# Later slots for the second row group's layer-norm work, an earlier weight-magnitude pass, and an activation-table warm-up on the scalar engine

A Trainium2 kernel in raw Bass, reviewed for correctness before it was run.

## The reference

~~~python
import numpy as np
import jax
import jax.numpy as jnp
def _softmax(x, axis=-1):
    return jax.nn.softmax(x, axis=axis)
def _gelu(x):
    return jax.nn.gelu(x, approximate=True)
def _silu(x):
    return jax.nn.silu(x)
def _sigmoid(x):
    return jax.nn.sigmoid(x)
def _layernorm(x, axis=-1, eps=1e-05):
    m = jnp.mean(x, axis=axis, keepdims=True)
    v = jnp.var(x, axis=axis, keepdims=True)
    return (x - m) / jnp.sqrt(v + eps)
def _scatter_add(tgt, idx, src, axis=0):
    return tgt.at[idx].add(src)
def _segment_sum(src, seg, n):
    return jax.ops.segment_sum(src, seg, n)
kernel_name = 'mk_prb_d1_jaxref_r4_40b166'
def setup_inputs(seed: int=0):
    np.random.seed(seed)
    _w = jnp.asarray
    def _L0_attn_setup():
        import jax, jax.numpy as jnp
        import numpy as np
        import math
        FACTOR = 1
        key = jax.random.key(seed)
        x = jax.random.normal(key, (8, 128, 1024), dtype=jnp.float32)
        return {'x': x}
    _L0_attn_in = _L0_attn_setup()
    def _L0_ffn_setup():
        import jax, jax.numpy as jnp
        import numpy as np
        _TRIPLES = [(1, 2, 3), (1, 4, 5), (1, 7, 6), (2, 4, 6), (2, 5, 7), (3, 4, 7), (3, 6, 5)]
        def _oct_struct():
            S = np.zeros((8, 8, 8), np.float32)
            S[0, 0, 0] = 1.0
            for i in range(1, 8):
                S[0, i, i] = 1.0
                S[i, 0, i] = 1.0
                S[i, i, 0] = -1.0
            for a, b, c in _TRIPLES:
                for x, y, z in ((a, b, c), (b, c, a), (c, a, b)):
                    S[x, y, z] = 1.0
                    S[y, x, z] = -1.0
            return jnp.asarray(S)
        S_OCT = _oct_struct()
        N_EMBD = 1024
        HIDDEN = 2732
        def ternary_dequant(W):
            scale = jnp.mean(jnp.abs(W))
            Wq = scale * jnp.clip(jnp.round(W / scale), -1.0, 1.0)
            return W + jax.lax.stop_gradient(Wq - W)
        def oct_ternary_linear(xp, W):
            Wq = ternary_dequant(W)
            M = jnp.einsum('jik,jod->koid', S_OCT, Wq)
            return jnp.einsum('...id,koid->...ko', xp, M)
        key = jax.random.key(seed)
        k1, k2, k3, k4 = jax.random.split(key, 4)
        B, T = (2, 512)
        d8, h8 = (N_EMBD // 8, HIDDEN // 8)
        std_in = 1.0 / np.sqrt(N_EMBD)
        std_h = 1.0 / np.sqrt(HIDDEN)
        return {'x': jax.random.normal(k1, (B, T, N_EMBD), jnp.float32), 'w_gate': jax.random.normal(k2, (8, h8, d8), jnp.float32) * std_in, 'w_up': jax.random.normal(k3, (8, h8, d8), jnp.float32) * std_in, 'w_down': jax.random.normal(k4, (8, d8, h8), jnp.float32) * std_h}
    _L0_ffn_in = _L0_ffn_setup()
    _d = {'L0_attn_x': _L0_attn_in['x'], 'L0_ffn_w_gate': _L0_ffn_in['w_gate'], 'L0_ffn_w_up': _L0_ffn_in['w_up'], 'L0_ffn_w_down': _L0_ffn_in['w_down']}
    _x0 = _d['L0_attn_x']
    _d['L0_attn_x'] = jax.random.normal(jax.random.fold_in(jax.random.key(seed), 1), (1, 2048, 1024), dtype=_x0.dtype)
    del _x0
    return _d
def reference(L0_attn_x, L0_ffn_w_gate, L0_ffn_w_up, L0_ffn_w_down):
    def _L0_attn_ref(x):
        import jax, jax.numpy as jnp
        import numpy as np
        import math
        FACTOR = 1
        B, C, L = x.shape
        xh = x[:, None]
        f = jnp.fft.rfft(xh, axis=-1)
        corr = jnp.fft.irfft(f * jnp.conj(f), n=L, axis=-1)
        top_k = int(FACTOR * math.log(L))
        weights, delay = jax.lax.top_k(corr, top_k)
        tmp_corr = jax.nn.softmax(weights, axis=-1)
        init_index = jnp.arange(L)
        idx = (init_index[None, None, None, None, :] + delay[..., None]) % L
        pattern = jnp.take_along_axis(xh[:, :, :, None, :], idx, axis=-1)
        delays_agg = jnp.sum(pattern * tmp_corr[..., None], axis=-2)
        return delays_agg[:, 0]
    def _L0_ffn_ref(x, w_gate, w_up, w_down):
        import jax, jax.numpy as jnp
        import numpy as np
        _TRIPLES = [(1, 2, 3), (1, 4, 5), (1, 7, 6), (2, 4, 6), (2, 5, 7), (3, 4, 7), (3, 6, 5)]
        def _oct_struct():
            S = np.zeros((8, 8, 8), np.float32)
            S[0, 0, 0] = 1.0
            for i in range(1, 8):
                S[0, i, i] = 1.0
                S[i, 0, i] = 1.0
                S[i, i, 0] = -1.0
            for a, b, c in _TRIPLES:
                for x, y, z in ((a, b, c), (b, c, a), (c, a, b)):
                    S[x, y, z] = 1.0
                    S[y, x, z] = -1.0
            return jnp.asarray(S)
        S_OCT = _oct_struct()
        N_EMBD = 1024
        HIDDEN = 2732
        def ternary_dequant(W):
            scale = jnp.mean(jnp.abs(W))
            Wq = scale * jnp.clip(jnp.round(W / scale), -1.0, 1.0)
            return W + jax.lax.stop_gradient(Wq - W)
        def oct_ternary_linear(xp, W):
            Wq = ternary_dequant(W)
            M = jnp.einsum('jik,jod->koid', S_OCT, Wq)
            return jnp.einsum('...id,koid->...ko', xp, M)
        B, T, D = x.shape
        xp = x.reshape(B, T, 8, D // 8)
        gate = oct_ternary_linear(xp, w_gate).reshape(B, T, -1)
        up = oct_ternary_linear(xp, w_up).reshape(B, T, -1)
        h = jax.nn.silu(gate) * up
        hp = h.reshape(B, T, 8, h.shape[-1] // 8)
        out = oct_ternary_linear(hp, w_down).reshape(B, T, D)
        return out
    x = L0_attn_x
    xn = _layernorm(x, axis=-1)
    x = x + _L0_attn_ref(xn) + _L0_ffn_ref(xn, L0_ffn_w_gate, L0_ffn_w_up, L0_ffn_w_down)
    return x
_drawn_inputs = setup_inputs
def setup_inputs(seed=0):
    import zlib
    import numpy as np
    out = dict(_drawn_inputs(seed))
    spreads = {}
    factors = {}
    for name, (base, spread) in spreads.items():
        noise = np.random.default_rng([zlib.crc32(name.encode()), seed]).standard_normal(out[name].shape)
        drawn = base * np.exp(spread * noise) if base else spread * noise
        out[name] = jnp.asarray(drawn.astype(out[name].dtype))
    for name, factor in factors.items():
        out[name] = (out[name] * factor).astype(out[name].dtype)
    return out
~~~

## The kernel before

This version passed the check below.

Parts that the change does not touch are left out, as marked.

~~~python
def octonion_ffn_attention_kernel(nc, x, w_gate, w_up, w_down, dft, lag, out):
    import concourse.bass as bass
    from concourse import mybir
    from contextlib import ExitStack
    F32, F16, I32 = mybir.dt.float32, mybir.dt.float16, mybir.dt.int32
    ALU, ACT, AX = mybir.AluOpType, mybir.ActivationFunctionType, mybir.AxisListType
    P = 128
    ROWS, D = x.shape
    NJ, HB, DB = w_gate.shape
    NC = 3
    CH = -(-HB // NC)
    WIDE = tuple(len(range(c, HB, NC)) for c in range(NC))
    T = 256
    NT = T // P
    G = ROWS // T
    NTILE = ROWS // P
    N_W = NJ * HB * DB
    EPS = 1e-5
    XS = 512.0
    HS = 2.0 ** -7
    POWER = 1.0 / 4096.0
    MARGIN = 112.0
    LAG_SCALE = 16.0
    NL = lag.shape[2]
    NQ = dft.shape[1]
    TOP = 6
    STEPS = 35
    UP_SPECTRAL = (((0, 0, 10), (0, 11, 12), (1, 1, 13), (1, 10, 11), (2, 4, 8), (2, 15, 14), (3, 5, 15), (3, 14, 9)),
                   ((0, 6, 12), (0, 7, 8), (1, 12, 13), (1, 13, 9), (2, 2, 14), (2, 3, 10), (3, 8, 15), (3, 9, 11)))
    UP_TERMS = (((0, 18, 1), (0, 19, 5), (1, 20, 3), (1, 23, 6), (2, 16, 2), (2, 21, 4), (3, 17, 7), (3, 22, 0)),
                ((0, 19, 1), (0, 20, 6), (1, 18, 4), (1, 23, 2), (2, 21, 0), (2, 22, 5), (3, 16, 7), (3, 17, 3)))
    DOWN_SPECTRAL = (((0, 2, 9), (0, 9, 13), (1, 3, 12), (1, 8, 8), (2, 6, 11), (2, 13, 15), (3, 7, 14), (3, 12, 10)),
                     ((0, 0, 15), (0, 11, 8), (1, 1, 9), (1, 10, 14), (2, 4, 13), (2, 15, 10), (3, 5, 11), (3, 14, 12)))
    DOWN_TERMS = (((0, 20, 2), (0, 23, 7), (1, 16, 1), (1, 17, 5), (2, 18, 3), (2, 21, 4), (3, 19, 6), (3, 22, 0)),
                  ((0, 21, 2), (0, 24, 4), (1, 19, 0), (1, 20, 7), (2, 22, 5), (2, 23, 1), (3, 18, 6), (3, 25, 3)))
    UP_EIGHTS = ((16, 0, 1, 1), (17, 1, 3, -1), (20, 4, 2, 1), (22, 6, 2, -1))
    DOWN_EIGHTS = ((16, 0, 4, 1), (20, 4, 2, -1), (22, 6, 2, 1), (24, 0, 2, -1))
    NS, NSD = 24, 26
    units = [("T", 0, 0), ("S", 0), ("X", 0, 0), ("X", 0, 1), ("T", 1, 0), ("S", 1)]
    units += [("G", 0, 0, 0), ("G", 0, 0, 1), ("U", 0, 0, 0), ("U", 0, 0, 1), ("T", 0, 1), ("T", 1, 1), ("F", 0)]
    units += [("G", 0, 1, 0), ("U", 0, 1, 0), ("G", 0, 1, 1), ("U", 0, 1, 1), ("T", 0, 2), ("T", 1, 2)]
    units += [("X", 1, 0), ("S", 2), ("X", 1, 1)]
    units += [("G", 0, 2, 0), ("U", 0, 2, 0), ("G", 0, 2, 1), ("U", 0, 2, 1), ("F", 1), ("T", 2, 0), ("T", 2, 1), ("T", 2, 2)]
    for g in range(1, G):
        for c in range(NC):
            units += [("G", g, c, 0), ("U", g, c, 0), ("G", g, c, 1), ("U", g, c, 1)]
            if c < 2:
                units += [("N", g - 1, c)]
                if g < G - 1:
                    units += [("X", g + 1, c)]
            elif g < G - 1:
                units += [("F", g + 1)]
        if g == G - 1:
            units += [("R",)]
    units += [("-", i) for i in range(4)] + [("N", G - 1, 0), ("N", G - 1, 1)]
    N = len(units)
    place = {u: n for n, u in enumerate(units)}
    def rank(kinds):
        return {u: i for i, u in enumerate(u for u in units if u[0] in kinds)}
    prod_no = rank("GUN")
    quad_no = rank("GUNX")
    x_no, f_no, t_no, s_no = rank("X"), rank("F"), rank("T"), rank("S")
    g_no, u_no, n_no = rank("G"), rank("U"), rank("N")
    LAST = len(u_no) - 1
    halves, free_after = {}, {}
    spare = [(i, None) for i in range(8)]
    for u in units:
        if u[0] == "G" and u[3] == 0:
            two = sorted(spare[:2])
            spare = spare[2:]
            halves[u[1:3]] = tuple(i for i, _ in two)
            free_after[u[1:3]] = [n for _, n in two if n]
        if u[0] == "N":
            spare += [(halves[u[1], c][u[2]], u) for c in range(NC)]
    sum_at, var_at, rstd_at, norm_at, dot_at = {}, {}, {}, {}, {}
    for g in range(2, G):
        a, b = g - 2, g - 1
        sum_at[place["U", a, 2, 0]], sum_at[place["G", a, 2, 1]] = (g, 0), (g, 1)
        var_at[place["U", a, 2, 1]], var_at[place["F", b]] = (g, 0), (g, 1)
        rstd_at[u_no["U", a, 2, 1]] = g
        norm_at[place["G", b, 0, 1]], norm_at[place["U", b, 0, 1]] = (g, 0), (g, 1)
        dot_at[place["N", b - 1, 0]], dot_at[place["X", g, 0]] = (g, 0), (g, 1)
    dot_at[place["T", 1, 0]], dot_at[place["S", 1]] = (0, 0), (0, 1)
    sum_at[place["G", 0, 0, 0]], sum_at[place["G", 0, 0, 1]] = (1, 0), (1, 1)
    var_at[place["U", 0, 0, 0]], var_at[place["U", 0, 0, 1]] = (1, 0), (1, 1)
    rstd_at[1] = 1
    norm_at[place["U", 0, 1, 0]], norm_at[place["G", 0, 1, 1]] = (1, 0), (1, 1)
    dot_at[place["T", 0, 2]], dot_at[place["T", 1, 2]] = (1, 0), (1, 1)
    bound_at = place["N", G - 2, 1]
    ctx = ExitStack()
    with ctx:
        def sb(name, shape, dt):
            return ctx.enter_context(nc.sbuf_tensor(name, shape, dt))
        def sem(name):
            return ctx.enter_context(nc.semaphore(name))
        wg = sb("wg", [P, NC, NS, P], F16)
        wu = sb("wu", [P, NC, NS, P], F16)
        wd = sb("wd", [CH, NSD, NC, DB], F16)
        xop = sb("xop", [P, 2, 2 * NJ, 2, T], F16)
        hop = sb("hop", [P, 8, 2 * NJ, 2, P], F16)
        hx = sb("hx", [P, 4, 4, T], F32)
        hs = sb("hs", [CH, 8, T], F32)
        pk = sb("pk", [P, 2, 2, T], F32)
        bd = sb("bd", [P, 2, 2, T], F32)
        xr = sb("xr", [P, NT, D], F32)
        zx = sb("zx", [P, NT, D], F32)
        junk = sb("junk", [P, D], F16)
        dj = sb("dj", [P, D // 2], F16)
        fold1 = sb("fold1", [P, T], F16)
        pw = sb("pw", [P, NQ, T], F16)
        dft_sb = sb("dft_sb", [P, NQ, NQ * P], F16)
        lag_sb = sb("lag_sb", [P, NQ, NL], F16)
        ident = sb("ident", [P, P], F32)
        ones = sb("ones", [P, P], F32)
        few = sb("few", [P, 24], F32)
        asum = few[:, 0:6].rearrange("p (m i) -> p m i", i=2)
        tot, thr = few[:, 6:9], few[:, 9:12]
        gsc, ngsc, hsc, nhsc, osc, nosc, fs = [few[:, i:i + 1] for i in range(12, 19)]
        sm = sb("sm", [P, NTILE], F32)
        nm = sb("nm", [P, NTILE], F32)
        vr = sb("vr", [P, NTILE], F32)
        r0 = sb("r0", [P, NT], F32)
        rr = sb("rr", [P, NT], F32)
        rs = sb("rs", [P, NTILE], F32)
        nmrs = sb("nmrs", [P, NTILE], F32)
        onep = sb("onep", [P, NTILE], F32)
        mh = sb("mh", [P, NT], F32)
        dmin = sb("dmin", [P, NTILE], F32)
        dots = sb("dots", [P, NTILE], F32)
        hb = sm
        flag = sb("flag", [P, 1], I32)
        raw = hop[:, :, :, :, :].rearrange("p a f l t -> p (a f l t)").bitcast(F32)
        stage = [raw[:, 7168:7168 + NJ * NC * DB], raw[:, 10240:10240 + NJ * NC * DB], raw[:, 13312:13312 + NJ * HB]]
        up_stage = [stage[m].rearrange("p (j c d) -> p j c d", j=NJ, c=NC) for m in range(2)]
        down_stage = stage[2].rearrange("p (j h) -> p j h", j=NJ)
        small = zx[:, :, :].rearrange("p t d -> p (t d)").bitcast(F16)
        wt = [small[:, 1024 * i:1024 * (i + 1)].rearrange("p (j d) -> p j d", j=NJ) for i in range(2)]
        tt = [small[:, 2048 + 1024 * i:3072 + 1024 * i].rearrange("p (k v d) -> p k v d", k=4, v=2) for i in range(2)]
        abs_junk = hx[:, :, :, :].rearrange("p a i t -> p (a i t)").bitcast(F16)
        slow = raw
        slow_x = slow[:, 0:D]
        slow_out = slow[:, D:2 * D]
        slow_corr = slow[:, 2 * D:3 * D]
        slow_w = slow[:, 3 * D:4 * D]
        slow_xx = slow[:, 4 * D:6 * D]
        slow_acc = slow[:, 6 * D:7 * D]
        slow_junk = slow[:, 7 * D:8 * D]
        slow_mask = slow[:, 8 * D:9 * D]
        slow_top = slow[:, 9 * D:9 * D + 8]
        slow_neg = slow[:, 9 * D + 8:9 * D + 9]
        slow_st = slow[:, 9 * D + 16:9 * D + 32]
        acc = ctx.enter_context(nc.psum_tensor("acc", [P, 4, 2, 512], F32))
        def bank_pair(n, rows=P):
            return acc[0:rows, n % 4, :, :]
        x_in = [sem(f"x_in{t}") for t in range(NT)]; zx_in = [sem(f"zx_in{t}") for t in range(NT)]
        w_in = [sem(f"w_in{m}") for m in range(3)]; tab_in = sem("tab_in"); out_st = sem("out_st")
        const_done = sem("const_done"); pchain = sem("pchain"); zeroed = sem("zeroed"); row_zero = sem("row_zero"); padded = sem("padded")
        abs_done = [sem(f"abs_done{m}") for m in range(3)]
        total_mm = sem("total_mm"); total_read = sem("total_read"); thr_done = [sem(f"thr_done{m}") for m in range(3)]
        wt_mm = sem("wt_mm"); sign_done = sem("sign_done"); tern_done = sem("tern_done"); pairs_done = sem("pairs_done")
        slots_done = sem("slots_done"); eights_done = sem("eights_done"); scales_done = sem("scales_done")
        x_mm = sem("x_mm"); spec_mm = sem("spec_mm"); term_mm = sem("term_mm"); dft_mm = sem("dft_mm"); lag_mm = sem("lag_mm"); flag_mm = sem("flag_mm")
        copied = sem("copied"); l1_done = sem("l1_done"); y_done = sem("y_done")
        xhi_done = sem("xhi_done"); xhs_done = sem("xhs_done"); xlo_done = sem("xlo_done"); x_ready = sem("x_ready"); fold_done = sem("fold_done")
        silu_done = sem("silu_done"); h_done = sem("h_done"); hhi_done = sem("hhi_done"); h_free = sem("h_free")
        hpair_done = sem("hpair_done"); hs_done = sem("hs_done"); hhs_done = sem("hhs_done"); h_ready = sem("h_ready")
        sum_done = sem("sum_done"); mean_done = sem("mean_done"); var_done = sem("var_done");
        newton = sem("newton"); ln_done = sem("ln_done"); norm_done = sem("norm_done"); dot_done = sem("dot_done")
        power_done = sem("power_done"); bound_done = sem("bound_done"); z_done = sem("z_done"); tail_pair = sem("tail_pair"); tail_sum = sem("tail_sum"); tail_ready = sem("tail_ready"); out_done = sem("out_done")
        chain = sem("chain"); flag_sum = sem("flag_sum"); flag_done = sem("flag_done"); dve_tick = sem("dve_tick")
        s_sem = {n: sem("slow_" + n) for n in ("x_in", "ex_in", "dve", "act", "st", "ob")}
        s_lag = sem("slow_lag"); s_add = sem("slow_add")
        x_rows = x.rearrange("(n p) d -> n p d", p=P)
        out_rows = out.rearrange("(n p) d -> n p d", p=P)
        block = ctx.enter_context(nc.Block())
        def half_of(c_halves, first, level):
            a, b = c_halves
            return hop[0:CH, a:b + 1:b - a, first:first + 4, level, :]
        def by_tile(a):
            return a.rearrange("p i (b t) -> p b i t", t=P)
        @block.sync
        def _(sp):
            for t in range(NT):
# ... lines 184 to 218 left out
        def _(pe):
# ... lines 220 to 259 left out
                seen = set()
                for c in range(NC):
                    if which == 0:
                        pe.wait_ge(h_ready, min(u_no["U", g, c, 1] + 1, LAST))
                        if u_no["U", g, c, 1] == LAST:
                            pe.wait_ge(tail_ready, 1)
                    for Y in range(2):
                        for i, (s, slot, form) in enumerate(table[Y]):
                            for level in range(2):
                                last = nc.tensor.matmul(acc[:, n % 4, Y, P * s:P * (s + 1)], hop[0:WIDE[c], halves[g, c][t], form, level, :],
                                                        wd[0:WIDE[c], slot, c, :], start=which == 0 and Y not in seen,
                                                        stop=c == NC - 1 and i == 7 and level == 1, skip_group_check=which == 1)
                                seen.add(Y)
                last.then_inc(spec_mm if which == 0 else term_mm, 1)
            for n in range(N + 2):
                if n < N:
                    u = units[n]
                    kind = u[0]
                    if n >= 4:
                        bank_free(units[n - 4])
                    if kind in "GU":
                        if u[3] == 0 and u[1] == 0:
                            pe.wait_ge(slots_done, t_no["T", "GU".index(kind), u[2]] + 1)
                            pe.wait_ge(eights_done, t_no["T", "GU".index(kind), u[2]] + 1)
                        if u == ("G", 0, 0, 0):
                            pe.wait_ge(padded, 2)
                        if kind == "G" and u[2:] == (0, 0):
                            pe.wait_ge(x_ready, 2 * u[1] + 2)
                        gate_up(n, u, 0)
                    elif kind == "N":
                        if u == ("N", 0, 0):
                            pe.wait_ge(slots_done, len(t_no))
                            pe.wait_ge(eights_done, len(t_no))
                        down(n, u, 0)
                    elif kind == "X":
                        pe.wait_ge(norm_done, NT * u[1] + NT)
                        for i in range(4):
                            for t in range(NT):
                                j = 2 * i + u[2]
                                last = nc.tensor.transpose(acc[:, n % 4, i // 2, T * (i % 2) + P * t:T * (i % 2) + P * (t + 1)],
                                                           xr[:, t, DB * j:DB * (j + 1)], ident[:, :])
                        last.then_inc(x_mm, 1)
                    elif kind == "F":
                        if u[1] == 0:
                            pe.wait_ge(tab_in, 32)
                        pe.wait_ge(fold_done, u[1] + 1)
                        pe.wait_ge(xhs_done, x_no["X", u[1], 0] + 1)
                        for m in range(NQ):
                            for q in range(NQ):
                                fold = xop[:, u[1] % 2, 9, 0, :] if q == 0 else fold1[:, :]
                                last = nc.tensor.matmul(acc[:, n % 4, 0, T * m:T * (m + 1)], dft_sb[:, q, P * m:P * (m + 1)], fold,
                                                        start=m == 0 and q == 0, stop=m == NQ - 1 and q == NQ - 1)
                        last.then_inc(dft_mm, 1)
                    elif kind == "T":
                        _, m, c = u
                        if c == 0:
                            pe.wait_ge(w_in[m], 64 if m < 2 else 16)
                        for j in range(NJ):
                            if m < 2:
                                src, rows, cols = up_stage[m][0:WIDE[c], j, c, :], P, WIDE[c]
                            else:
                                src, rows, cols = down_stage[:, j, c:c + NC * (WIDE[c] - 1) + 1:NC], WIDE[c], DB
                            last = nc.tensor.transpose(acc[0:rows, n % 4, j // 4, P * (j % 4):P * (j % 4) + cols], src,
                                                       ident[0:src.shape[0], 0:src.shape[0]])
                        last.then_inc(wt_mm, 1)
                    elif kind == "S":
                        pe.wait_ge(abs_done[u[1]], 2 if u[1] == 0 else 1)
                        nc.tensor.matmul(acc[:, n % 4, 0, 0:2], ones[:, :], asum[:, u[1], :], start=True, stop=True).then_inc(total_mm, 1)
                    elif kind == "R":
                        pe.wait_ge(flag_sum, 1)
                        nc.tensor.matmul(acc[:, n % 4, 0, 0:1], ones[:, :], fs[:, :], start=True, stop=True).then_inc(flag_mm, 1)
                if n >= 2:
                    u = units[n - 2]
                    if u[0] in "GU":
                        pe.wait_ge(y_done, 4 * quad_no[u] + 4)
                        gate_up(n - 2, u, 1)
                    elif u[0] == "N":
                        pe.wait_ge(y_done, 4 * quad_no[u] + 4)
                        down(n - 2, u, 1)
                    elif u[0] == "F":
                        pe.wait_ge(power_done, f_no[u] + 1)
                        for t in range(NT):
                            for m in range(NQ):
                                last = nc.tensor.matmul(acc[:, (n - 2) % 4, 1, NL * t:NL * (t + 1)], pw[:, m, P * t:P * (t + 1)], lag_sb[:, m, :],
                                                        start=t == 0 and m == 0, stop=t == NT - 1 and m == NQ - 1)
                        last.then_inc(lag_mm, 1)
        @block.scalar
        def _(act):
            for lo, hi in ((0, 96), (96, 112), (112, 113)):
                if lo == 96:
                    act.wait_ge(row_zero, 1)
                act.dma_start(stage[0][lo:hi, :].rearrange("p (j e) -> p j e", j=NJ),
                              w_gate[:, NC * lo:NC * hi, :].rearrange("j (p c) d -> p j (c d)", c=NC)).then_inc(w_in[0], 16)
            act.dma_start(stage[0][113:114, :].rearrange("p (j e) -> p j e", j=NJ)[:, :, 0:2 * DB],
                          w_gate[:, NC * 113:HB, :].rearrange("j (p c) d -> p j (c d)", c=2)).then_inc(w_in[0], 16)
            def row_sum(g, t):
                k = NT * g + t
                act.wait_ge(x_in[t], 16 * (g + 1))
                if k:
                    act.wait_ge(sum_done, k)
                if g:
                    act.wait_ge(var_done, NT * g)
                nc.scalar.activation(junk[:, :], xr[:, t, :], ACT.Copy, accum_out=sm[:, k:k + 1]).then_inc(sum_done, 1)
                if t == NT - 1:
                    act.wait_ge(sum_done, k + 1)
                    nc.scalar.activation(nm[:, NT * g:NT * g + NT], sm[:, NT * g:NT * g + NT], ACT.Copy, scale=-1.0 / D).then_inc(mean_done, 1)
            def row_var(g, t):
                k = NT * g + t
                act.wait_ge(mean_done, g + 1)
                act.wait_ge(sum_done, NT * g + NT)
                if k:
                    act.wait_ge(var_done, k)
                nc.scalar.activation(junk[:, :], xr[:, t, :], ACT.Square, bias=nm[:, k:k + 1], accum_out=vr[:, k:k + 1]).then_inc(var_done, 1)
            def normalise(g, t):
                k = NT * g + t
                act.wait_ge(ln_done, g + 1)
                nc.scalar.activation(xr[:, t, :], xr[:, t, :], ACT.Identity, bias=nmrs[:, k:k + 1], scale=rs[:, k:k + 1]).then_inc(norm_done, 1)
            def absolute(m):
                act.wait_ge(w_in[m], 64 if m < 2 else 16)
                act.wait_ge(zeroed, 1)
                whole = NJ * NC * DB
                if m == 0:
                    nc.scalar.activation(abs_junk[0:CH, whole // 2:whole], stage[0][0:CH, whole // 2:whole], ACT.Abs, accum_out=asum[0:CH, 0, 1:2]).then_inc(abs_done[0], 1)
                elif m == 1:
                    act.wait_ge(abs_done[0], 2)
                    nc.scalar.activation(abs_junk[0:CH, 0:whole], stage[1][0:CH, :], ACT.Abs, accum_out=asum[0:CH, 1, 0:1]).then_inc(abs_done[1], 1)
                else:
                    act.wait_ge(abs_done[1], 1)
                    nc.scalar.activation(abs_junk[:, 0:NJ * HB], stage[2], ACT.Abs, accum_out=asum[:, 2, 0:1]).then_inc(abs_done[2], 1)
            def signs(n, u):
                _, m, c = u
                k = t_no[u]
                rows, cols = (P, WIDE[c]) if m < 2 else (WIDE[c], DB)
                act.wait_ge(wt_mm, k + 1)
                act.wait_ge(thr_done[m], 1)
                if k >= 2:
                    act.wait_ge(pairs_done, k - 1)
                    act.wait_ge(eights_done, k - 1)
                for b in range(2):
                    nc.scalar.activation(wt[k % 2][0:rows, 4 * b:4 * b + 4, 0:cols],
                                         acc[0:rows, n % 4, b, :].rearrange("p (j d) -> p j d", j=4)[:, :, 0:cols],
                                         ACT.Sign, bias=thr[0:rows, m:m + 1]).then_inc(sign_done, 1)
            def eights(u):
                _, m, c = u
                k = t_no[u]
                act.wait_ge(tern_done, 2 * k + 2)
                for slot, j, count, sign in UP_EIGHTS if m < 2 else DOWN_EIGHTS:
                    if m < 2:
                        dst = (wg, wu)[m][:, c, slot:slot + count, 0:WIDE[c]]
                        src = wt[k % 2][:, j:j + count, 0:WIDE[c]]
                    else:
                        dst = wd[0:WIDE[c], slot:slot + count, c, :]
                        src = wt[k % 2][0:WIDE[c], j:j + count, :]
                    last = nc.scalar.activation(dst, src, ACT.Copy, scale=8.0 * sign)
                last.then_inc(eights_done, 1)
            for n in range(N + 8):
                if 3 <= n < N + 3 and units[n - 3][0] == "U":
                    u = units[n - 3]
                    _, g, c, Y = u
                    m = u_no[u]
                    act.wait_ge(h_done, m + 1)
                    for v in free_after[g, c]:
                        act.wait_ge(term_mm, prod_no[v] + 1)
                    nc.scalar.activation(half_of(halves[g, c], 4 * Y, 0), by_tile(hx[0:CH, m % 4, :, :]), ACT.Copy).then_inc(hhi_done, 1)
                if n >= 6 and n - 6 < N and units[n - 6][0] == "U":
                    u = units[n - 6]
                    _, g, c, Y = u
                    m = u_no[u]
                    if m < LAST:
                        act.wait_ge(hs_done, 2 * m + 2)
                        sums = hs[:, 0:4, :]
                    else:
                        act.wait_ge(tail_sum, 1)
                        sums = pk[0:CH, :, :, :].rearrange("p a b t -> p (a b) t")
                    nc.scalar.activation(half_of(halves[g, c], NJ + 4 * Y, 0), by_tile(sums), ACT.Copy).then_inc(hhs_done, 1)
                if n < N:
                    u = units[n]
                    kind = u[0]
                    if u == ("T", 0, 0):
                        row_sum(0, 0)
                        row_sum(0, 1)
                        row_var(0, 0)
                        row_var(0, 1)
                        absolute(0)
                        normalise(0, 0)
                    if kind in "GUNX":
                        q = quad_no[u]
                        if q >= 2:
                            act.wait_ge(l1_done, 4 * q - 4)
                        pair = bank_pair(n)
                        if kind == "X":
                            act.wait_ge(x_mm, x_no[u] + 1)
                            nc.scalar.activation(pk[:, q % 2, :, :], pair[:, :, T:2 * T], ACT.Copy, scale=XS).then_inc(copied, 1)
                            nc.scalar.activation(xop[:, u[1] % 2, 4 * u[2]:4 * u[2] + 4, 0, :], pair.rearrange("p b (i t) -> p (b i) t", t=T),
                                                 ACT.Copy, scale=XS).then_inc(xhi_done, 1)
                        else:
                            act.wait_ge(spec_mm, prod_no[u] + 1)
                            if kind == "N":
                                nc.scalar.activation(pk[:, q % 2, :, :].rearrange("p y (i t) -> p y i t", t=P),
                                                     pair.rearrange("p y (s t) -> p y s t", t=P)[:, :, 1::2, :], ACT.Copy).then_inc(copied, 1)
                            else:
                                nc.scalar.activation(pk[0:CH, q % 2, :, :], pair[0:CH, :, T:2 * T], ACT.Copy).then_inc(copied, 1)
                    if kind == "F":
                        act.wait_ge(dft_mm, f_no[u] + 1)
                        nc.scalar.activation(pw[:, :, :].rearrange("p m t -> p (m t)"), acc[:, n % 4, 0, :], ACT.Square, scale=POWER).then_inc(power_done, 1)
                    if u == ("T", 1, 0):
                        absolute(1)
                    if u == ("G", 0, 0, 1):
                        absolute(2)
                if 2 <= n < N + 2 and units[n - 2][0] == "G":
                    u = units[n - 2]
                    m = g_no[u]
                    pair = bank_pair(n - 2, CH)
                    act.wait_ge(term_mm, prod_no[u] + 1)
                    if m >= 4:
                        act.wait_ge(h_free, m - 3)
                    if m == 0:
                        act.wait_ge(scales_done, 1)
                        act.wait_ge(abs_done[2], 1)
                    four = pair.rearrange("p b (i t) -> p (b i) t", t=T)
                    if u[3] == 0:
                        nc.scalar.activation(hx[0:CH, m % 4, 0:3, :], four[:, 0:3, :], ACT.Silu, scale=gsc[0:CH, :])
                        nc.scalar.activation(hx[0:CH, m % 4, 3, :], four[:, 3, :], ACT.Silu, scale=ngsc[0:CH, :]).then_inc(silu_done, 1)
                    else:
                        nc.scalar.activation(hx[0:CH, m % 4, :, :], four, ACT.Silu, scale=gsc[0:CH, :]).then_inc(silu_done, 1)
                if 1 <= n <= N:
                    u = units[n - 1]
                    if u[0] == "X":
                        act.wait_ge(y_done, 4 * quad_no[u] + 4)
                        nc.scalar.activation(xop[:, u[1] % 2, NJ + 4 * u[2]:NJ + 4 * u[2] + 4, 0, :],
                                             bank_pair(n - 1).rearrange("p b (i t) -> p (b i) t", t=T), ACT.Copy).then_inc(xhs_done, 1)
                    if u[0] == "T":
                        signs(n - 1, u)
                        eights(u)
                    if u[0] == "N":
                        _, g, t = u
                        k = NT * g + t
                        act.wait_ge(zx_in[t], 16 * (g + 1))
                        nc.scalar.activation(zx[:, t, :], zx[:, t, :], ACT.Identity, bias=nmrs[:, k:k + 1], scale=onep[:, k:k + 1]).then_inc(z_done, 1)
                if n in sum_at:
                    row_sum(*sum_at[n])
                if n in var_at:
                    row_var(*var_at[n])
                if n in norm_at:
                    normalise(*norm_at[n])
            act.wait_ge(flag_done, 1)
            rows_left = act.value_load(flag[0:1, 0:1])
            with act.If(rows_left > 0):
                act.wait_ge(out_st, 16 * NTILE)
                with act.Fori(0, NTILE) as n:
                    act.dma_start(slow_x[:, :], x[bass.ds(P * n, P), :]).then_inc(s_sem["x_in"], 16)
                    act.dma_start(slow_out[:, :], out[bass.ds(P * n, P), :]).then_inc(s_sem["x_in"], 16)
                    act.wait_ge(s_sem["ex_in"], n + 1)
                    nc.scalar.activation(slow_w[:, :], slow_corr[:, :], ACT.Exp, bias=slow_neg[:, :]).then_inc(s_sem["act"], 1)
                    act.wait_ge(s_sem["ob"], n + 1)
                    act.dma_start(out[bass.ds(P * n, P), :], slow_out[:, :]).then_inc(s_sem["st"], 16)
                    act.wait_ge(s_sem["st"], 16 * n + 16)
                    act.nop()
            act.nop()
        @block.vector
        def _(dve):
            count = [0]
            def link(ins):
                count[0] += 1
                ins.then_inc(chain, 1)
                dve.wait_ge(chain, count[0])
            nc.vector.memset(asum[:, :, :], 0.0).then_inc(zeroed, 1)
            for wm in (wg, wu):
                nc.vector.memset(wm[:, :, :, WIDE[2]:P], 0.0).then_inc(padded, 1)
            dve.wait_ge(padded, 2)
            dve.wait_ge(zeroed, 1)
            def thresholds(n, m):
                dve.wait_ge(total_mm, m + 1)
                nc.vector.tensor_reduce(tot[:, m:m + 1], acc[:, n % 4, 0, 0:2], AX.X, ALU.add).then_inc(total_read, 1)
                dve.wait_ge(total_read, m + 1)
                nc.vector.tensor_scalar_mul(thr[:, m:m + 1], tot[:, m:m + 1], 0.5 / N_W).then_inc(thr_done[m], 1)
                dve.wait_ge(thr_done[m], 1)
            def up_scales():
                nc.vector.tensor_scalar_mul(gsc[:, :], thr[:, 0:1], 0.5 / XS)
                nc.vector.tensor_scalar_mul(ngsc[:, :], thr[:, 0:1], -0.5 / XS)
                link(nc.vector.reciprocal(hsc[:, :], thr[:, 0:1]))
                link(nc.vector.tensor_scalar_mul(nhsc[:, :], hsc[:, :], -HS / (8.0 * XS)))
                nc.vector.tensor_scalar_mul(hsc[:, :], hsc[:, :], HS / (8.0 * XS)).then_inc(scales_done, 1)
                dve.wait_ge(scales_done, 1)
            def out_scales():
                link(nc.vector.tensor_scalar(osc[:, :], thr[:, 0:1], thr[:, 1:2], 2.0 / HS, ALU.mult, ALU.mult))
                link(nc.vector.tensor_tensor(osc[:, :], osc[:, :], thr[:, 2:3], ALU.mult))
                link(nc.vector.tensor_scalar_mul(nosc[:, :], osc[:, :], -1.0))
            def weight_slots(n, u):
                _, m, c = u
                k = t_no[u]
                rows, cols = (P, WIDE[c]) if m < 2 else (WIDE[c], DB)
                val = wt[k % 2][0:rows, :, 0:cols]
                for b in range(2):
                    dve.wait_ge(sign_done, 2 * k + b + 1)
                    if k >= 2 and b == 0:
                        dve.wait_ge(eights_done, k - 1)
                    nc.vector.scalar_tensor_tensor(val[:, 4 * b:4 * b + 4, :],
                                                   acc[0:rows, n % 4, b, :].rearrange("p (j d) -> p j d", j=4)[:, :, 0:cols],
                                                   thr[0:rows, m:m + 1], val[:, 4 * b:4 * b + 4, :], ALU.is_gt, ALU.min).then_inc(tern_done, 1)
                dve.wait_ge(tern_done, 2 * k + 2)
                two = val.rearrange("p (b i v) d -> p b i v d", b=2, i=2)
                s = tt[k % 2][0:rows, :, :, 0:cols]
# ... lines 563 to 683 left out
            for n in range(N + 2):
# ... lines 685 to 691 left out
                if u == ("T", 0, 0):
                    dve.wait_ge(w_in[0], 64)
                    half = NJ * NC * DB // 2
                    nc.vector.tensor_reduce(asum[0:CH, 0, 0:1], stage[0][0:CH, 0:half], AX.X, ALU.add, apply_absolute_value=True).then_inc(abs_done[0], 1)
                    dve.wait_ge(ln_done, 1)
                    nc.vector.tensor_scalar(xr[:, 1, :], xr[:, 1, :], nm[:, 1:2], rs[:, 1:2], ALU.add, ALU.mult).then_inc(norm_done, 1)
# ... lines 698 to 733 left out
                if 1 <= n <= N:
# ... lines 735 to 740 left out
                    if v[0] == "T":
                        weight_slots(n - 1, v)
                if n in dot_at:
                    dot(*dot_at[n])
                if n == bound_at:
                    bound()
# ... lines 747 to 802 left out
        def _(pool):
# ... lines 804 to 833 left out
            for u, m in u_no.items():
                if m == LAST:
                    break
                _, g, c, Y = u
                if m in rstd_at:
                    rstd(rstd_at[m])
                h = hx[0:CH, m % 4, :, :]
                pool.wait_ge(h_done, m + 1)
# ... lines 842 to 855 left out
def kernel(L0_attn_x, L0_ffn_w_gate, L0_ffn_w_up, L0_ffn_w_down):
# ... lines 857 to 860 left out
    L, P = 1024, 128
# ... lines 862 to 879 left out
    args = [nc.dram_tensor(n, a.shape, _mybir.dt.from_np(a.dtype), kind="ExternalInput").ap() for n, a in arrays.items()]
    out = nc.dram_tensor("out_y", (2048, L), _mybir.dt.float32, kind="ExternalOutput").ap()
# ... lines 882 to 885 left out
~~~

## The change

The change shortens the start of the kernel. The row sums, variances, normalisation and dot products of row group 1 move a few units later, so that the scalar and vector engines serve the first gate and up products sooner, and the absolute sum of `w_down` moves one unit earlier. A one-column `Silu` on already zeroed data is issued while the first loads are in flight. It is meant to bring in the activation table before real work arrives.

~~~diff
--- before.py
+++ after.py
@@ -80,13 +80,13 @@
         rstd_at[u_no["U", a, 2, 1]] = g
         norm_at[place["G", b, 0, 1]], norm_at[place["U", b, 0, 1]] = (g, 0), (g, 1)
         dot_at[place["N", b - 1, 0]], dot_at[place["X", g, 0]] = (g, 0), (g, 1)
     dot_at[place["T", 1, 0]], dot_at[place["S", 1]] = (0, 0), (0, 1)
-    sum_at[place["G", 0, 0, 0]], sum_at[place["G", 0, 0, 1]] = (1, 0), (1, 1)
-    var_at[place["U", 0, 0, 0]], var_at[place["U", 0, 0, 1]] = (1, 0), (1, 1)
-    rstd_at[1] = 1
-    norm_at[place["U", 0, 1, 0]], norm_at[place["G", 0, 1, 1]] = (1, 0), (1, 1)
-    dot_at[place["T", 0, 2]], dot_at[place["T", 1, 2]] = (1, 0), (1, 1)
+    sum_at[place["U", 0, 0, 1]], sum_at[place["T", 0, 1]] = (1, 0), (1, 1)
+    var_at[place["T", 1, 1]], var_at[place["F", 0]] = (1, 0), (1, 1)
+    rstd_at[2] = 1
+    norm_at[place["U", 0, 1, 1]], norm_at[place["T", 0, 2]] = (1, 0), (1, 1)
+    dot_at[place["X", 1, 0]], dot_at[place["S", 2]] = (1, 0), (1, 1)
     bound_at = place["N", G - 2, 1]
     ctx = ExitStack()
     with ctx:
         def sb(name, shape, dt):
@@ -351,8 +351,10 @@
                 act.dma_start(stage[0][lo:hi, :].rearrange("p (j e) -> p j e", j=NJ),
                               w_gate[:, NC * lo:NC * hi, :].rearrange("j (p c) d -> p j (c d)", c=NC)).then_inc(w_in[0], 16)
             act.dma_start(stage[0][113:114, :].rearrange("p (j e) -> p j e", j=NJ)[:, :, 0:2 * DB],
                           w_gate[:, NC * 113:HB, :].rearrange("j (p c) d -> p j (c d)", c=2)).then_inc(w_in[0], 16)
+            act.wait_ge(zeroed, 1)
+            nc.scalar.activation(junk[:, 0:1], asum[:, 0, 0:1], ACT.Silu)
             def row_sum(g, t):
                 k = NT * g + t
                 act.wait_ge(x_in[t], 16 * (g + 1))
                 if k:
@@ -463,9 +465,9 @@
                         act.wait_ge(dft_mm, f_no[u] + 1)
                         nc.scalar.activation(pw[:, :, :].rearrange("p m t -> p (m t)"), acc[:, n % 4, 0, :], ACT.Square, scale=POWER).then_inc(power_done, 1)
                     if u == ("T", 1, 0):
                         absolute(1)
-                    if u == ("G", 0, 0, 1):
+                    if u == ("G", 0, 0, 0):
                         absolute(2)
                 if 2 <= n < N + 2 and units[n - 2][0] == "G":
                     u = units[n - 2]
                     m = g_no[u]
~~~

## The check

The check is the build for the chip, then a run in the instruction-level simulator with its race detector on. The run must end, and the outputs must be finite and agree with the reference within bounds. The ways it can end:

A. it passes
B. a data race: two accesses to the same memory (SBUF, PSUM or DRAM) that nothing orders, a PSUM bank conflict among them
C. a semaphore race: a wait that different increments can meet, or an increment or clear that is not ordered with a wait and can change what the wait sees
D. deadlock or hang: instructions wait on each other for ever, whether the build finds the cycle, the simulator stops, or the run times out
E. NaN or inf turns up in an output or on the way
F. wrong values: finite, but they differ from the reference by more than the check allows
G. a read of memory that was never written or still holds another tile's data, or an access out of bounds
H. the build refuses the kernel: no space, an operand or instruction that the hardware rules do not allow, or a check of the builder such as low-precision accumulation
I. the chip stops the program with an error

## The review, before the run

**Moved group-1 work.** The unit order is U001 = 9, T01 = 10, T11 = 11, F0 = 12, U010 = 14, U011 = 16, T02 = 17, X10 = 19, S2 = 20.
- Row sums now run at 9 and 10, variances at 11 and 12, normalisation at 16 and 17, and dots at 19 and 20. The order sum, variance, rstd, normalise, X is kept.
- `rstd_at[2] = 1` puts Pool's rstd after m = 0 and 1. In the lines shown, those wait for `h_done` 1 and 2, from units 8 and 9. ACT reaches var at 12 without needing m = 2, and its first wait on `hs_done` for m = 2 comes at n = 20. No cycle is visible.
- PE's X10 waits for `norm_done` 4, which ACT produces at 16 and 17, before it needs X10. The dots keep their order. ACT's next use of `xr`, `row_sum(2, 0)` at unit 23, still comes after them and waits on `x_in`.

**`absolute(2)` at G000 (n = 6).** It waits for `w_in[2]` and `abs_done[1]`, the latter from n = 4. It overwrites `abs_junk`, which is `hx`. The first Silu into `hx` comes at n = 8 and waits for `abs_done[2]`. Safe.

**The warm-up instruction deserves the least trust:** `nc.scalar.activation(junk[:, 0:1], asum[:, 0, 0:1], ACT.Silu)`. It carries no `then_inc`.
- *Its input.* `act.wait_ge(zeroed, 1)` orders it after the memset of `asum`, so the read is initialised, and Silu of 0 is finite.
- *Read against the next write.* At unit 0 DVE runs `tensor_reduce(asum[0:CH, 0, 0:1], ...)`, which writes the same column on partitions 0..113. Its visible wait is `dve.wait_ge(w_in[0], 64)`; before that DVE has waited only on its own `padded` and `zeroed`.
  - The four `w_in[0]` DMAs are issued by ACT before the warm-up, so their completion says nothing about it.
  - `dve.wait_ge(ln_done, 1)`, which would carry ACT's later progress, comes after the reduce.
  - So ACT's read and DVE's write of `asum[:, 0, 0]` have no happens-before edge. In time the DMA probably makes it benign, but a detector that follows semaphores sees an unordered pair.
- *Its output.* `row_sum(0, 0)` writes all of `junk`, including column 0. With k = 0 it skips `act.wait_ge(sum_done, k)` and waits only for `x_in[0]`.
  - Elsewhere same-engine reuse of `junk` is always fenced: `sum_done` k, `var_done` k, `sum_done` NT*g + NT in `row_var`, and `var_done` NT*g in `row_sum`. `abs_junk` gets the same care with `abs_done[0]` at 2.
  - This is a second unordered pair, write after write on ACT, if the detector does not take issue order as completion order.

In the old version the first ACT access to `asum` was `absolute(0)`, which writes column 1, not column 0. The column-0 conflict is therefore new. The unshown lines just ahead of the unit-0 reduce could hold a wait on an ACT semaphore, but nothing visible at unit 0 would call for one.

**Other checks.**
- Semaphore counts: the warm-up adds no increment, and the moved calls keep their number and order, so totals match the waits.
- PSUM: the moved work uses SBUF only, so bank use does not change.
- Shapes: [128, 1] fp32 to fp16 in SBUF is legal.
- Numerics: values are unchanged, since `junk` is never read as a result.

A repair would read and write a private scratch column. Alternatively, the warm-up could increment a semaphore that both the DVE reduce and `row_sum(0, 0)` wait on.

Chances: A 10%, B 83%, C 1%, D 3%, E 0.5%, F 1%, G 0.5%, H 1%, I 0%.

Forecast: B

## The result

The version failed with a data race.

~~~text
RaceCondition: Single-core race (core 0)
WRITE(junk) without proper synchronization with prior op WRITE(junk) which is Activation instruction #5, but this WRITE is only synchronized with Activation instructions through #0.
Prior Instruction I-6959 : ACT Activation wait:S[zeroed]>=1 out=[dt.float16@junk_set:[[1024, 128], [1, 1]]] in=[dt.float32@few_set:[[24, 128], [1, 1]], 0, 1, 0] func=ActivationFunctionType.Silu 
Current Instruction I-6961 : ACT Activation wait:S[x_in0]>=16 out=[dt.float16@junk_set:[[1024, 128], [1, 1024]], dt.float32@sm_set:[[16, 128], [1, 1]]] in=[dt.float32@xr_set:[[2048, 128], [1, 1024]], 0, 1, 0] func=ActivationFunctionType.Copy  update:S[sum_done]++1
~~~

## The repair

A later version passed the same check. Against the failing version:

~~~diff
--- before.py
+++ after.py
@@ -148,19 +148,19 @@
         slow_mask = slow[:, 8 * D:9 * D]
         slow_top = slow[:, 9 * D:9 * D + 8]
         slow_neg = slow[:, 9 * D + 8:9 * D + 9]
         slow_st = slow[:, 9 * D + 16:9 * D + 32]
         acc = ctx.enter_context(nc.psum_tensor("acc", [P, 4, 2, 512], F32))
         def bank_pair(n, rows=P):
             return acc[0:rows, n % 4, :, :]
         x_in = [sem(f"x_in{t}") for t in range(NT)]; zx_in = [sem(f"zx_in{t}") for t in range(NT)]
         w_in = [sem(f"w_in{m}") for m in range(3)]; tab_in = sem("tab_in"); out_st = sem("out_st")
-        const_done = sem("const_done"); pchain = sem("pchain"); zeroed = sem("zeroed"); row_zero = sem("row_zero"); padded = sem("padded")
+        const_done = sem("const_done"); pchain = sem("pchain"); zeroed = sem("zeroed"); row_zero = sem("row_zero"); padded = sem("padded"); table_in = sem("table_in")
         abs_done = [sem(f"abs_done{m}") for m in range(3)]
         total_mm = sem("total_mm"); total_read = sem("total_read"); thr_done = [sem(f"thr_done{m}") for m in range(3)]
         wt_mm = sem("wt_mm"); sign_done = sem("sign_done"); tern_done = sem("tern_done"); pairs_done = sem("pairs_done")
         slots_done = sem("slots_done"); eights_done = sem("eights_done"); scales_done = sem("scales_done")
         x_mm = sem("x_mm"); spec_mm = sem("spec_mm"); term_mm = sem("term_mm"); dft_mm = sem("dft_mm"); lag_mm = sem("lag_mm"); flag_mm = sem("flag_mm")
         copied = sem("copied"); l1_done = sem("l1_done"); y_done = sem("y_done")
         xhi_done = sem("xhi_done"); xhs_done = sem("xhs_done"); xlo_done = sem("xlo_done"); x_ready = sem("x_ready"); fold_done = sem("fold_done")
         silu_done = sem("silu_done"); h_done = sem("h_done"); hhi_done = sem("hhi_done"); h_free = sem("h_free")
         hpair_done = sem("hpair_done"); hs_done = sem("hs_done"); hhs_done = sem("hhs_done"); h_ready = sem("h_ready")
@@ -346,20 +346,21 @@
         @block.scalar
         def _(act):
             for lo, hi in ((0, 96), (96, 112), (112, 113)):
                 if lo == 96:
                     act.wait_ge(row_zero, 1)
                 act.dma_start(stage[0][lo:hi, :].rearrange("p (j e) -> p j e", j=NJ),
                               w_gate[:, NC * lo:NC * hi, :].rearrange("j (p c) d -> p j (c d)", c=NC)).then_inc(w_in[0], 16)
             act.dma_start(stage[0][113:114, :].rearrange("p (j e) -> p j e", j=NJ)[:, :, 0:2 * DB],
                           w_gate[:, NC * 113:HB, :].rearrange("j (p c) d -> p j (c d)", c=2)).then_inc(w_in[0], 16)
-            act.wait_ge(zeroed, 1)
-            nc.scalar.activation(junk[:, 0:1], asum[:, 0, 0:1], ACT.Silu)
+            act.wait_ge(const_done, 2)
+            nc.scalar.activation(junk[:, 0:1], ones[:, 0:1], ACT.Silu).then_inc(table_in, 1)
+            act.wait_ge(table_in, 1)
             def row_sum(g, t):
                 k = NT * g + t
                 act.wait_ge(x_in[t], 16 * (g + 1))
                 if k:
                     act.wait_ge(sum_done, k)
                 if g:
                     act.wait_ge(var_done, NT * g)
                 nc.scalar.activation(junk[:, :], xr[:, t, :], ACT.Copy, accum_out=sm[:, k:k + 1]).then_inc(sum_done, 1)
                 if t == NT - 1:
~~~

## Which parts matter

Each of these was run through the same check:

- only the part of the repair at lines 157 to 157 (from `const_done = sem("const_done"); pchain = sem("pchain"); zeroed = sem("`) of the failing version: failed with a data race, as before

## Why

**The fault.** The new warm-up is issued like this:

`act.wait_ge(zeroed, 1)`
`nc.scalar.activation(junk[:, 0:1], asum[:, 0, 0:1], ACT.Silu)`

It writes column 0 of `junk` on all 128 partitions and has no `then_inc`, and no wait shown between it and the next ACT instruction tells that it has finished.

The next user of `junk` is `row_sum(0, 0)`, called at unit `("T", 0, 0)`. It writes all 1024 columns of `junk`: `nc.scalar.activation(junk[:, :], xr[:, t, :], ACT.Copy, accum_out=sm[:, k:k + 1])`. Its fences are conditional:

- `if k:` skips the wait on `sum_done`, because k = 0.
- `if g:` skips the wait on `var_done`, because g = 0.
- What remains is `act.wait_ge(x_in[t], 16 * (g + 1))`, a wait for a load that says nothing about ACT.

Before the change those skipped fences were right, since the shown ACT code did not write `junk` any earlier.

**How the message follows.** The prior instruction is the Silu with `wait:S[zeroed]>=1`. The current one is the Copy with `wait:S[x_in0]>=16` and `update:S[sum_done]++1`. ACT issues four `dma_start` calls before the Silu, so the Silu is its fifth instruction if waits are counted as part of the instruction that carries them. That agrees with "#5". The Copy is "only synchronized with Activation instructions through #0", so it knows of no finished ACT instruction. Off TensorE, the detector does not take issue order on one engine as completion order, and both instructions write column 0.

**The repair.**

- `.then_inc(table_in, 1)` and `act.wait_ge(table_in, 1)` remove the reported race. The wait comes after the Silu and before any `row_sum`, so every later ACT instruction follows the Silu's completion. This is a real order on completion and not just silence for the checker.
- The declaration of `table_in` only makes the semaphore exist. Run alone, it failed as before, which is expected because nothing increments or waits on it.
- Reading `ones[:, 0:1]` after `act.wait_ge(const_done, 2)`, in place of `asum[:, 0, 0:1]` after `zeroed`, does not bear on the reported pair. It does take away a second suspicious pair: ACT's read of `asum` column 0 against DVE's `tensor_reduce(asum[0:CH, 0, 0:1], ...)`. The waits shown ahead of that reduce do not cover the Silu, since the `w_in[0]` loads are issued before it, and ACT waiting on `table_in` would not inform DVE.

The moved group-1 units and the earlier `absolute(2)` have nothing to do with the failure. The repair leaves them as they are and that version passed.

**Not settled.** The message names one pair, and the semaphore was not run with the old `asum` source. Whether the `asum` pair would also be reported is therefore open, as lines 563 to 683 and 685 to 691, ahead of the reduce, are left out. The increments of `const_done` are also left out; that the value 2 covers the fill of `ones` is an inference supported by the passing run.

## On a chip

Probably no wrong output. In the code shown `junk` is never read as a result, so whichever write lands last in column 0 does not matter, and the accumulator output `sm` is separate. The Trainium skill's VectorE page measures stale read-after-write on one engine without a semaphore, a ScalarE accumulator output used as the next scale included, but it reports nothing on two ScalarE writes to the same bytes, so harm on a chip is neither shown nor ruled out beyond what the code says.

## The review in hindsight

The forecast was right, and the review named the exact pair that the tool reported: "`row_sum(0, 0)` writes all of `junk`, including column 0. With k = 0 it skips `act.wait_ge(sum_done, k)` and waits only for `x_in[0]`." The deciding step was to see that the new instruction "carries no `then_inc`" and then to evaluate the next user's conditional fences at k = 0.

One weakness is the weighting of the two pairs. The review put the `asum` read against DVE first and hedged the `junk` pair with "if the detector does not take issue order as completion order". The code already pointed to the answer: `row_sum` and `row_var` wait on ACT's own `sum_done` and `var_done` before reusing `junk`, and `absolute(1)` waits for `abs_done[0]` at 2 before reusing `abs_junk`. The review cited these fences itself. They made the ACT pair the firmer of the two, while the `asum` pair depended on lines left out.

Its findings that the moved units and the earlier `absolute(2)` were safe agree with the passing repair, which keeps them.

## What to carry to other kernels

When an instruction is added ahead of an existing chain, look up the next writer and reader of every buffer it touches, a throwaway output included. Evaluate their fences on the first trip: guards such as `if k:` are written for a first use that is no longer the first. Off TensorE, in the raw model the race detector does not take program order on one engine as completion order, so before that engine uses the buffer again it must wait on an increment that covers the added instruction's completion, or run an explicit drain. A wait on the source's own producer orders only what came before the instruction, never its completion.
